# Thinning of buffer-reuse semaphore waits across the Pool, ACT, DVE and PE streams of the two-layer graph kernel, with the first layer-3 Pool trip peeled

A Trainium2 kernel in raw Bass, reviewed for correctness before it was run.

## The reference

~~~python
import numpy as np
import jax
import jax.numpy as jnp
def _softmax(x, axis=-1):
    return jax.nn.softmax(x, axis=axis)
def _gelu(x):
    return jax.nn.gelu(x, approximate=True)
def _silu(x):
    return jax.nn.silu(x)
def _sigmoid(x):
    return jax.nn.sigmoid(x)
def _layernorm(x, axis=-1, eps=1e-05):
    m = jnp.mean(x, axis=axis, keepdims=True)
    v = jnp.var(x, axis=axis, keepdims=True)
    return (x - m) / jnp.sqrt(v + eps)
def _scatter_add(tgt, idx, src, axis=0):
    return tgt.at[idx].add(src)
def _segment_sum(src, seg, n):
    return jax.ops.segment_sum(src, seg, n)
kernel_name = 'mk_adj_resnorm_d2_adj_r2_18570c'
def setup_inputs(seed: int=0):
    np.random.seed(seed)
    _w = jnp.asarray
    def _rec_inputs():
        import jax
        import jax.numpy as jnp
        _gk = jax.random.key(seed)
        x = -0.0005207 + 1.001 * jax.random.normal(jax.random.fold_in(_gk, 1), (4096, 128), jnp.float32)
        _a = jax.random.bernoulli(jax.random.fold_in(_gk, 2), 0.00390625, (4096, 4096))
        _a = jnp.logical_or(_a, jnp.swapaxes(_a, -1, -2))
        _a = jnp.logical_or(_a, jnp.eye(4096, dtype=bool))
        _af = _a.astype(jnp.float32)
        _af = _af * jax.random.uniform(jax.random.fold_in(_gk, 3), (4096, 4096), jnp.float32, 0.05, 5.41998)
        adj = _af
        return (x, adj)
    x, adj = _rec_inputs()
    def _L0_gnn_setup():
        import jax, jax.numpy as jnp
        import numpy as np
        N = 4096
        C = 128
        key = jax.random.key(seed)
        k1, k2, k3 = jax.random.split(key, 3)
        x = jax.random.normal(k1, (N, C), dtype=jnp.float32)
        evals = jax.random.uniform(k2, (N,), dtype=jnp.float32)
        evecs = jax.random.normal(k3, (N, N), dtype=jnp.float32)
        t = jnp.ones((1,), dtype=jnp.float32)
        return {'x': x, 'evals': evals, 'evecs': evecs, 't': t}
    _L0_gnn_all = _L0_gnn_setup()
    _L0_gnn_in = {k: v for k, v in _L0_gnn_all.items() if k in ('evals', 't')}
    del _L0_gnn_all
    def _L1_gnn_setup():
        import jax, jax.numpy as jnp
        import numpy as np
        key = jax.random.key(seed)
        k1, k2, k3, k4 = jax.random.split(key, 4)
        N, H = (4096, 128)
        inputs = jax.random.normal(k1, (N, H), dtype=jnp.float32)
        adj = jax.random.uniform(k2, (N, N), dtype=jnp.float32)
        W = jax.random.normal(k3, (H, H), dtype=jnp.float32)
        b = jax.random.normal(k4, (H,), dtype=jnpp.float32) if False else jax.random.normal(k4, (H,), dtype=jnp.float32)
        return {'inputs': inputs, 'adj': adj, 'W': W, 'b': b}
    _L1_gnn_all = _L1_gnn_setup()
    _L1_gnn_in = {k: v for k, v in _L1_gnn_all.items() if k in ('W', 'b')}
    del _L1_gnn_all
    return {'x': x, 'adj': adj, 'L0_gnn_evals': _L0_gnn_in['evals'], 'L0_gnn_t': _L0_gnn_in['t'], 'L1_gnn_W': _L1_gnn_in['W'], 'L1_gnn_b': _L1_gnn_in['b']}
def reference(x, adj, L0_gnn_evals, L0_gnn_t, L1_gnn_W, L1_gnn_b):
    import jax
    import jax.numpy as jnp
    def _L0_gnn_ref(x, evals, evecs, t):
        import jax, jax.numpy as jnp
        import numpy as np
        N = 4096
        C = 128
        t_eff = jnp.clip(t[0], 1e-08, None)
        x_spec = jnp.einsum('nk,nc->kc', evecs, x)
        coefs = jnp.exp(-evals * t_eff)[:, None]
        out = jnp.einsum('nk,kc->nc', evecs, coefs * x_spec)
        return out
    def _L1_gnn_ref(inputs, adj, W, b):
        import jax, jax.numpy as jnp
        import numpy as np
        N = adj.shape[0]
        adj_hat = adj + jnp.eye(N, dtype=adj.dtype)
        deg = jnp.sum(adj_hat, axis=1, keepdims=True)
        adj_norm = adj_hat / deg
        pre_sup = inputs @ W
        out = adj_norm @ pre_sup + b
        return jnp.tanh(out)
    x = _layernorm(x + _L0_gnn_ref(x, L0_gnn_evals, adj, L0_gnn_t), axis=-1)
    x = _layernorm(x + _L1_gnn_ref(x, adj, L1_gnn_W, L1_gnn_b), axis=-1)
    return x
_drawn_inputs = setup_inputs
def setup_inputs(seed=0):
    import zlib
    import numpy as np
    out = dict(_drawn_inputs(seed))
    spreads = {}
    factors = {}
    for name, (base, spread) in spreads.items():
        noise = np.random.default_rng([zlib.crc32(name.encode()), seed]).standard_normal(out[name].shape)
        drawn = base * np.exp(spread * noise) if base else spread * noise
        out[name] = jnp.asarray(drawn.astype(out[name].dtype))
    for name, factor in factors.items():
        out[name] = (out[name] * factor).astype(out[name].dtype)
    return out
~~~

## The kernel before

This version passed the check below.

~~~python
import concourse.bass as bass
from concourse import mybir
from contextlib import ExitStack
def spectral_then_graph_conv(nc, x, adj, evals, t, W, b, out):
    f32 = mybir.dt.float32
    f32r = mybir.dt.float32r
    ALU = mybir.AluOpType
    ACT = mybir.ActivationFunctionType
    P = 128
    N, C = x.shape
    assert C == P and N % (4 * P) == 0
    R = 4
    CW = 512
    NG = N // (R * P)
    NK = N // CW
    JB = CW // P
    PAIRS = 2 * NK
    RING = 4
    LAG = 2
    LAST = NG - 1
    EPS = 1e-5
    assert NG == NK and NG % 2 == 0
    ORDER = {2: list(range(NK)), 3: [*range(1, NK), 0]}
    AT_ACC, AT_TURN, AT_SUM = 2, 4, 5
    AT_X1T, AT_X1T_OUT, AT_P, AT_P_OUT = 10, 11, 12, 13
    AT_TANH, AT_STATS3, AT_STORE = 8, 10, 15
    adj_v = adj.rearrange("(g r p) (k w) -> g k p r w", r=R, p=P, w=CW)
    x_v = x.rearrange("(j p) c -> p j c", p=P)
    out_v = out.rearrange("(g r p) c -> g p r c", r=R, p=P)
    ctx = ExitStack()
    with ctx:
        def sb(name, shape, dt=f32):
            return ctx.enter_context(nc.sbuf_tensor(name, shape, dt))
        def sem(name):
            return ctx.enter_context(nc.semaphore(name))
        raw = sb("raw", [P, NK, R, CW])
        hi = sb("hi", [P, RING, 2 * CW], f32r)
        lo = sb("lo", [P, RING, 2 * CW], f32r)
        x_sb = sb("x_sb", [P, NG, R * C])
        xg_hi = sb("xg_hi", [P, 2, R * C], f32r)
        xg_lo = sb("xg_lo", [P, 2, R * C], f32r)
        s_hi = sb("s_hi", [P, N // P * C], f32r)
        s_lo = sb("s_lo", [P, N // P * C], f32r)
        p_hi = sb("p_hi", [P, NG, R * C], f32r)
        p_lo = sb("p_lo", [P, NG, R * C], f32r)
        stage = sb("stage", [P, 2, CW])
        x1_g = sb("x1_g", [P, R * C])
        h_g = sb("h_g", [P, R * C])
        th_g = sb("th_g", [P, R * C])
        y_g = sb("y_g", [P, R * C])
        o_g = sb("o_g", [P, R * C])
        ident = sb("ident", [P, P])
        w_sb = sb("w_sb", [P, C])
        b_bc = sb("b_bc", [P, C])
        ev = sb("ev", [N // P, P])
        t_bc = sb("t_bc", [N // P, 1])
        neg_t = sb("neg_t", [N // P, 1])
        ex = sb("ex", [N // P, P])
        coef = sb("coef", [P, N // P])
        rsum = sb("rsum", [P, NG, R * NK])
        deg = sb("deg", [P, R])
        deg1 = sb("deg1", [P, R])
        rdeg = sb("rdeg", [P, R])
        stats = sb("stats", [P, R, 6])
        msum, mdif, m2, mean, between, var = (sb(n, [P, R]) for n in ("msum", "mdif", "m2", "mean", "between", "var"))
        cen_g = sb("cen_g", [P, R * C])
        eps_sb = sb("eps_sb", [P, R])
        veps = sb("veps", [P, R])
        rstd = sb("rstd", [P, R])
        mhalf = sb("mhalf", [P, R])
        ps = ctx.enter_context(nc.psum_tensor("ps", [P, 8, CW], f32))
        acc = ps[:, 4:6, :]
        bank_a = ps[:, 6, :]
        bank_b = ps[:, 7, :]
        raw_in = [sem(f"raw_in{k}") for k in range(NK)]
        x_in, x_rest_in, w_in, b_in, ev_in, t_in = map(sem, ("x_in", "x_rest_in", "w_in", "b_in", "ev_in", "t_in"))
        stored = sem("stored")
        ident0, ident_ready = sem("ident0"), sem("ident_ready")
        mhalf_ready, eps_ready = sem("mhalf_ready"), sem("eps_ready")
        negt_ready, exp_ready, coefT_done, coef_ready = map(sem, ("negt_ready", "exp_ready", "coefT_done", "coef_ready"))
        xhi_ready, x_ready = sem("xhi_ready"), sem("x_ready")
        hi1_ready, lo1_ready, mm1_done = sem("hi1_ready"), sem("lo1_ready"), sem("mm1_done")
        spec_out, sT_done, shi_ready, s_ready = map(sem, ("spec_out", "sT_done", "shi_ready", "s_ready"))
        turned, hi_ready, lo_ready, mm_done = map(sem, ("turned", "hi_ready", "lo_ready", "mm_done"))
        acc_out, accT_done = sem("acc_out"), sem("accT_done")
        sum2, st2, halves2, betw2, mv2, ve2, cen2, rs2, x1_ready, x1_kept = map(
            sem, ("sum2", "st2", "halves2", "betw2", "mv2", "ve2", "cen2", "rs2", "x1_ready", "x1_kept"))
        x1T_done, x1T_ready, xw_done, phi_ready, p_ready = map(sem, ("x1T_done", "x1T_ready", "xw_done", "phi_ready", "p_ready"))
        sum3, sum3b, deg_s, deg1_s, rdeg_s, pre3, tanh_ready, y_ready = map(
            sem, ("sum3", "sum3b", "deg_s", "deg1_s", "rdeg_s", "pre3", "tanh_ready", "y_ready"))
        st3, halves3, betw3, mv3, ve3, cen3, rs3, out_ready = map(
            sem, ("st3", "halves3", "betw3", "mv3", "ve3", "cen3", "rs3", "out_ready"))
        block = ctx.enter_context(nc.Block())
        def group(which, e):
            return LAST - e if which == 2 else e - NG
        def loads(which, e):
            return e + NG if which == 2 else e + NG - 1
        def run_visits(eng, visit):
            visit(2, 0, None)
            with eng.Fori(1, NG) as e:
                visit(2, e, 2)
            visit(3, NG, 2)
            with eng.Fori(NG + 1, 2 * NG) as e:
                visit(3, e, 3)
        @block.sync
        def _(sp):
            def load(g, k, freed=None, count=None):
                if freed is not None:
                    sp.compute_val(adj_v[g, k].offset * 4)
                    sp.wait_ge(freed, count)
                sp.dma_start(raw[:, k], adj_v[g, k]).then_inc(raw_in[k], 16)
            sp.dma_start(x_sb[:, 0, :].rearrange("p (j c) -> p j c", c=C), x_v[:, 0:R, :]).then_inc(x_in, 16)
            load(0, 0)
            load(0, 1)
            sp.dma_start(x_sb[:, 1:NG, :].rearrange("p g (j c) -> p (g j) c", c=C),
                         x_v[:, R:N // P, :]).then_inc(x_rest_in, 16)
            for k in range(2, NK):
                load(0, k)
            with sp.Fori(1, NG) as v:
                for k in range(NK):
                    load(v, k, lo1_ready, (v - 1) * NK + (k + 1))
            with sp.Fori(1, NG) as e:
                for k in range(NK):
                    load(group(2, e), k, turned, (e - 1) * PAIRS + (2 * k + 2))
            with sp.Fori(NG + 1, 2 * NG) as e:
                for n, k in enumerate(ORDER[3]):
                    load(group(3, e), k, turned, (e - 1) * PAIRS + (2 * n + 2))
        @block.gpsimd
        def _(pool):
            nc.gpsimd.memset(ident[:, :], 0.0).then_inc(ident0, 1)
            pool.wait_ge(ident0, 1)
            nc.gpsimd.affine_select(out=ident[:, :], in_=ident[:, :], compare_op=ALU.not_equal, fill=1.0,
                                    base=0, pattern=[[-1, P]], channel_multiplier=1).then_inc(ident_ready, 1)
            nc.gpsimd.memset(mhalf[:, :], -0.5).then_inc(mhalf_ready, 1)
            pool.wait_ge(mhalf_ready, 1)
            nc.gpsimd.memset(eps_sb[:, :], EPS).then_inc(eps_ready, 1)
            pool.wait_ge(eps_ready, 1)
            def by_row(a):
                return a.unsqueeze(2).to_broadcast([P, R, C])
            def blocks(a):
                return a.rearrange("p (r c) -> p r c", c=C)
            def normalise(src, n, mv_sem, ve_sem, rs_sem, cen_sem):
                pool.wait_ge(mv_sem, n + 1)
                nc.gpsimd.tensor_tensor(veps[:, :], var[:, :], eps_sb[:, :], ALU.add).then_inc(ve_sem, 1)
                nc.gpsimd.tensor_tensor(blocks(cen_g[:, :]), blocks(src[:, :]), by_row(mean[:, :]),
                                        ALU.subtract).then_inc(cen_sem, 1)
                pool.wait_ge(ve_sem, n + 1)
                nc.gpsimd.tensor_tensor(rstd[:, :], veps[:, :], mhalf[:, :], ALU.pow).then_inc(rs_sem, 1)
                pool.wait_ge(cen_sem, n + 1)
                pool.wait_ge(rs_sem, n + 1)
            def scaled(dst):
                return nc.gpsimd.tensor_tensor(blocks(dst), blocks(cen_g[:, :]), by_row(rstd[:, :]), ALU.mult)
            def end2(n, g):
                normalise(h_g, n, mv2, ve2, rs2, cen2)
                pool.wait_ge(x1T_done, n)
                scaled(x1_g[:, :]).then_inc(x1_ready, 1)
                scaled(x_sb[:, g, :]).then_inc(x1_kept, 1)
            def end3(n, g):
                pool.wait_ge(x1_kept, NG)
                pool.wait_ge(tanh_ready, n + 1)
                nc.gpsimd.tensor_tensor(y_g[:, :], x_sb[:, g, :], th_g[:, :], ALU.add).then_inc(y_ready, 1)
                normalise(y_g, n, mv3, ve3, rs3, cen3)
                pool.wait_ge(stored, 16 * n)
                scaled(o_g[:, :]).then_inc(out_ready, 1)
            with pool.Fori(0, NG) as n:
                end2(n, LAST - n)
            with pool.Fori(0, NG) as n:
                end3(n, n)
        @block.scalar
        def _(act):
            act.dma_start(ev[:, :], evals.rearrange("(j p) -> j p", p=P)).then_inc(ev_in, 16)
            act.dma_start(t_bc[:, :], t.rearrange("(a n) -> a n", a=1).to_broadcast([N // P, 1])).then_inc(t_in, 16)
            act.dma_start(w_sb[:, :], W).then_inc(w_in, 16)
            act.dma_start(b_bc[:, :], b.rearrange("(a n) -> a n", a=1).to_broadcast([P, C])).then_inc(b_in, 16)
            act.wait_ge(ev_in, 16)
            act.wait_ge(negt_ready, 1)
            nc.scalar.activation(ex[:, :], ev[:, :], ACT.Exp, scale=neg_t[:, 0:1]).then_inc(exp_ready, 1)
            def split_x(v, par):
                if isinstance(v, int) and v == 0:
                    act.wait_ge(x_in, 16)
                else:
                    act.wait_ge(x_rest_in, 16)
                nc.scalar.activation(xg_hi[:, par, :], x_sb[:, v, :], ACT.Copy).then_inc(xhi_ready, 1)
            def chunk1(v, k):
                s = k % 2
                act.wait_ge(raw_in[k], 16 * v + 16)
                if not (isinstance(v, int) and v == 0 and k < 2):
                    act.wait_ge(mm1_done, NK * v + (k - 1))
                for r in range(R):
                    last = nc.scalar.activation(hi[:, 2 * s + r // 2, (r % 2) * CW:(r % 2 + 1) * CW],
                                                raw[:, k, r, :], ACT.Copy,
                                                accum_out=rsum[:, v, r * NK + k:r * NK + k + 1])
                last.then_inc(hi1_ready, 1)
            def visit1(v, par):
                for k in range(NK):
                    chunk1(v, k)
                    if k == NK // 2:
                        split_x(v + 1, 1 - par)
            split_x(0, 0)
            visit1(0, 0)
            with act.Fori(0, (NG - 2) // 2) as d:
                visit1(2 * d + 1, 1)
                visit1(2 * d + 2, 0)
            for i in range(NK + 4):
                if i < NK:
                    chunk1(LAST, i)
                if 0 <= (k := i - 2) < NK:
                    act.wait_ge(mm1_done, NK * LAST + k + 1)
                    if k >= 2:
                        act.wait_ge(sT_done, k - 1)
                    nc.scalar.activation(stage[:, k % 2, :], ps[:, k, :], ACT.Copy).then_inc(spec_out, 1)
                if 0 <= (k := i - 4) < NK:
                    act.wait_ge(sT_done, k + 1)
                    if k == 0:
                        act.wait_ge(coef_ready, 1)
                    for jj in range(JB):
                        j = k * JB + jj
                        last = nc.scalar.activation(s_hi[:, j * C:(j + 1) * C], ps[:, k, jj * C:(jj + 1) * C],
                                                    ACT.Copy, scale=coef[:, j:j + 1])
                    last.then_inc(shi_ready, 1)
            def acc_to_stage(e):
                act.wait_ge(mm_done, (e + 1) * PAIRS)
                act.wait_ge(accT_done, e)
                nc.scalar.activation(stage[:, 0, :], acc[:, e % 2, :], ACT.Copy).then_inc(acc_out, 1)
            def ending(which, e, q):
                if q == AT_ACC:
                    acc_to_stage(e)
                if which == 2:
                    n, g = e, group(2, e)
                    if q == AT_X1T_OUT:
                        act.wait_ge(x1T_done, n + 1)
                        act.wait_ge(xw_done, n)
                        nc.scalar.activation(stage[:, 1, :], bank_b, ACT.Copy).then_inc(x1T_ready, 1)
                    if q == AT_P_OUT:
                        act.wait_ge(xw_done, n + 1)
                        nc.scalar.activation(p_hi[:, g, :], bank_a, ACT.Copy).then_inc(phi_ready, 1)
                if which == 3:
                    n, g = e - NG, group(3, e)
                    if q == AT_TANH:
                        act.wait_ge(pre3, n + 1)
                        act.wait_ge(y_ready, n)
                        nc.scalar.activation(th_g[:, :], h_g[:, :], ACT.Tanh).then_inc(tanh_ready, 1)
                    if q == AT_STORE:
                        act.wait_ge(out_ready, n + 1)
                        act.dma_start(out_v[g], o_g[:, :].rearrange("p (r c) -> p r c", c=C)).then_inc(stored, 16)
            def visit(which, e, before):
                for q in range(PAIRS):
                    act.wait_ge(turned, e * PAIRS + q + 1)
                    if before or q >= RING:
                        act.wait_ge(mm_done, e * PAIRS + (q - RING + 1))
                    nc.scalar.activation(hi[:, q % RING, :], ps[:, 2 * (q % 2):2 * (q % 2) + 2, :], ACT.Copy)\
                        .then_inc(hi_ready, 1)
                    if before:
                        ending(before, e - 1, q)
            run_visits(act, visit)
            for q in range(PAIRS):
                ending(3, 2 * NG - 1, q)
            act.wait_ge(stored, 16 * NG)
        @block.vector
        def _(dve):
            dve.wait_ge(t_in, 16)
            nc.vector.tensor_scalar(neg_t[:, :], t_bc[:, :], 1e-8, -1.0, ALU.max, ALU.mult).then_inc(negt_ready, 1)
            def split_x(v, par):
                dve.wait_ge(xhi_ready, v + 1)
                nc.vector.tensor_tensor(xg_lo[:, par, :], x_sb[:, v, :], xg_hi[:, par, :].bitcast(f32),
                                        ALU.subtract).then_inc(x_ready, 1)
            def chunk1(v, k):
                s = k % 2
                dve.wait_ge(hi1_ready, NK * v + k + 1)
                nc.vector.tensor_tensor(lo[:, 2 * s:2 * s + 2, :].rearrange("p a n -> p (a n)"),
                                        raw[:, k, :, :].rearrange("p r n -> p (r n)"),
                                        hi[:, 2 * s:2 * s + 2, :].rearrange("p a n -> p (a n)").bitcast(f32),
                                        ALU.subtract).then_inc(lo1_ready, 1)
            def visit1(v, par):
                for k in range(NK):
                    chunk1(v, k)
                    if k == NK // 2:
                        split_x(v + 1, 1 - par)
            split_x(0, 0)
            chunk1(0, 0)
            dve.wait_ge(coefT_done, 1)
            nc.vector.tensor_copy(coef[:, :], ps[:, NK - 1, 0:N // P]).then_inc(coef_ready, 1)
            for k in range(1, NK):
                chunk1(0, k)
            split_x(1, 1)
            with dve.Fori(0, (NG - 2) // 2) as d:
                visit1(2 * d + 1, 1)
                visit1(2 * d + 2, 0)
            for i in range(NK + 4):
                if i < NK:
                    chunk1(LAST, i)
                if 0 <= (k := i - 4) < NK:
                    dve.wait_ge(shi_ready, k + 1)
                    for jj in range(JB):
                        j = k * JB + jj
                        last = nc.vector.scalar_tensor_tensor(
                            out=s_lo[:, j * C:(j + 1) * C], in0=ps[:, k, jj * C:(jj + 1) * C],
                            scalar=coef[:, j:j + 1], in1=s_hi[:, j * C:(j + 1) * C].bitcast(f32),
                            op0=ALU.mult, op1=ALU.subtract)
                    last.then_inc(s_ready, 1)
            g_before = [None]
            def layer_stats(src, ready, n, st, halves, betw, done):
                dve.wait_ge(ready, n + 1)
                for r in range(R):
                    last = nc.vector.bn_stats(stats[:, r, :], src[:, r * C:(r + 1) * C])
                last.then_inc(st, 1)
                dve.wait_ge(st, n + 1)
                even, odd = stats[:, :, 0:3], stats[:, :, 3:6]
                nc.vector.tensor_tensor(msum[:, :], even[:, :, 1], odd[:, :, 1], ALU.add)
                nc.vector.tensor_tensor(mdif[:, :], even[:, :, 1], odd[:, :, 1], ALU.subtract)
                nc.vector.tensor_tensor(m2[:, :], even[:, :, 2], odd[:, :, 2], ALU.add).then_inc(halves, 1)
                dve.wait_ge(halves, n + 1)
                nc.vector.tensor_scalar(mean[:, :], msum[:, :], 0.5, None, ALU.mult)
                nc.vector.scalar_tensor_tensor(out=between[:, :], in0=mdif[:, :], scalar=0.25, in1=mdif[:, :],
                                               op0=ALU.mult, op1=ALU.mult).then_inc(betw, 1)
                dve.wait_ge(betw, n + 1)
                nc.vector.scalar_tensor_tensor(out=var[:, :], in0=m2[:, :], scalar=1.0 / C, in1=between[:, :],
                                               op0=ALU.mult, op1=ALU.add).then_inc(done, 1)
            def ending(which, e, q):
                if which == 2:
                    n, g = e, g_before[0]
                    if q == AT_SUM:
                        dve.wait_ge(accT_done, e + 1)
                        dve.wait_ge(x1_kept, n)
                        nc.vector.tensor_tensor(h_g[:, :], bank_a, x_sb[:, g, :], ALU.add).then_inc(sum2, 1)
                        layer_stats(h_g, sum2, n, st2, halves2, betw2, mv2)
                    if q == AT_P_OUT:
                        dve.wait_ge(phi_ready, n + 1)
                        nc.vector.tensor_tensor(p_lo[:, g, :], bank_a, p_hi[:, g, :].bitcast(f32),
                                                ALU.subtract).then_inc(p_ready, 1)
                if which == 3:
                    n, g = e - NG, g_before[0]
                    if q == AT_SUM:
                        dve.wait_ge(accT_done, e + 1)
                        dve.wait_ge(tanh_ready, n)
                        nc.vector.tensor_tensor(h_g[:, :], bank_a, p_hi[:, g, :].bitcast(f32), ALU.add)\
                            .then_inc(sum3, 1)
                        nc.vector.tensor_reduce(deg[:, :], rsum[:, g, :].rearrange("p (r k) -> p r k", k=NK),
                                                mybir.AxisListType.X, ALU.add).then_inc(deg_s, 1)
                        dve.wait_ge(sum3, n + 1)
                        nc.vector.tensor_tensor(h_g[:, :], h_g[:, :], p_lo[:, g, :].bitcast(f32), ALU.add)\
                            .then_inc(sum3b, 1)
                        dve.wait_ge(deg_s, n + 1)
                        nc.vector.tensor_scalar_add(deg1[:, :], deg[:, :], 1.0).then_inc(deg1_s, 1)
                        dve.wait_ge(deg1_s, n + 1)
                        nc.vector.reciprocal(rdeg[:, :], deg1[:, :]).then_inc(rdeg_s, 1)
                        dve.wait_ge(sum3b, n + 1)
                        dve.wait_ge(rdeg_s, n + 1)
                        for r in range(R):
                            last = nc.vector.scalar_tensor_tensor(
                                out=h_g[:, r * C:(r + 1) * C], in0=h_g[:, r * C:(r + 1) * C],
                                scalar=rdeg[:, r:r + 1], in1=b_bc[:, :], op0=ALU.mult, op1=ALU.add)
                        last.then_inc(pre3, 1)
                    if q == AT_STATS3:
                        dve.wait_ge(out_ready, n)
                        layer_stats(y_g, y_ready, n, st3, halves3, betw3, mv3)
            def visit(which, e, before):
                if before:
                    g_before[0] = group(before, e - 1)
                    if not isinstance(e, int):
                        dve.compute_val(x_sb[:, g_before[0], :].offset)
                for q in range(PAIRS):
                    dve.wait_ge(hi_ready, e * PAIRS + q + 1)
                    nc.vector.tensor_tensor(lo[:, q % RING, :],
                                            ps[:, 2 * (q % 2):2 * (q % 2) + 2, :].rearrange("p a n -> p (a n)"),
                                            hi[:, q % RING, :].bitcast(f32), ALU.subtract).then_inc(lo_ready, 1)
                    if before:
                        ending(before, e - 1, q)
            dve.wait_ge(x_rest_in, 16)
            dve.wait_ge(b_in, 16)
            run_visits(dve, visit)
            g_before[0] = LAST
            for q in range(PAIRS):
                ending(3, 2 * NG - 1, q)
        @block.tensor
        def _(pe):
            pe.wait_ge(ident_ready, 1)
            pe.wait_ge(exp_ready, 1)
            nc.tensor.transpose(ps[:, NK - 1, 0:N // P], ex[:, :], ident[0:N // P, 0:N // P]).then_inc(coefT_done, 1)
            def chunk1(v, k, par, first, final):
                pe.wait_ge(lo1_ready, NK * v + k + 1)
                s = k % 2
                for r in range(R):
                    xh, xl = (a[:, par, r * C:(r + 1) * C] for a in (xg_hi, xg_lo))
                    ah, al = (a[:, 2 * s + r // 2, (r % 2) * CW:(r % 2 + 1) * CW] for a in (hi, lo))
                    nc.tensor.matmul(ps[:, k, :], xh, ah, start=first and r == 0, stop=False)
                    nc.tensor.matmul(ps[:, k, :], xh, al, start=False, stop=False)
                    last = nc.tensor.matmul(ps[:, k, :], xl, ah, start=False, stop=final and r == R - 1)
                last.then_inc(mm1_done, 1)
            def visit1(v, par, first=False):
                pe.wait_ge(x_ready, v + 1)
                for k in range(NK):
                    if first and k == NK - 1:
                        pe.wait_ge(coef_ready, 1)
                    chunk1(v, k, par, first, False)
            visit1(0, 0, first=True)
            with pe.Fori(0, (NG - 2) // 2) as d:
                visit1(2 * d + 1, 1)
                visit1(2 * d + 2, 0)
            pe.wait_ge(x_ready, NG)
            for i in range(NK + 2):
                if i < NK:
                    chunk1(LAST, i, 1, False, True)
                if 0 <= (k := i - 2) < NK:
                    pe.wait_ge(spec_out, k + 1)
                    for jj in range(JB):
                        last = nc.tensor.transpose(ps[:, k, jj * C:(jj + 1) * C],
                                                   stage[:, k % 2, jj * P:(jj + 1) * P], ident[:, :])
                    last.then_inc(sT_done, 1)
            def turn(which, e, q):
                k = ORDER[which][q // 2]
                if q % 2 == 0:
                    pe.wait_ge(raw_in[k], loads(which, e) * 16)
                for jj in range(2):
                    cols = (2 * (q % 2) + jj) * P
                    for r in range(R):
                        last = nc.tensor.transpose(ps[:, 2 * (q % 2) + jj, r * P:(r + 1) * P],
                                                   raw[:, k, r, cols:cols + P], ident[:, :])
                last.then_inc(turned, 1)
            def products(which, e, q):
                k = ORDER[which][q // 2]
                v_hi, v_lo = (s_hi, s_lo) if which == 2 else \
                    (a[:, :, :].rearrange("p g n -> p (g n)") for a in (p_hi, p_lo))
                out_t = acc[:, e % 2, :]
                for jj in range(2):
                    j = k * JB + 2 * (q % 2) + jj
                    vh, vl = (a[:, j * C:(j + 1) * C] for a in (v_hi, v_lo))
                    ah, al = (a[:, q % RING, jj * CW:(jj + 1) * CW] for a in (hi, lo))
                    nc.tensor.matmul(out_t, vh, ah, start=q == 0 and jj == 0, stop=False)
                    nc.tensor.matmul(out_t, vh, al, start=False, stop=False)
                    last = nc.tensor.matmul(out_t, vl, ah, start=False, stop=q == PAIRS - 1 and jj == 1)
                last.then_inc(mm_done, 1)
            def ending(which, e, q):
                if q == AT_TURN:
                    pe.wait_ge(acc_out, e + 1)
                    if which == 2:
                        pe.wait_ge(p_ready, e)
                    else:
                        pe.wait_ge(sum3, e - NG)
                    for r in range(R):
                        last = nc.tensor.transpose(bank_a[:, r * C:(r + 1) * C], stage[:, 0, r * P:(r + 1) * P],
                                                   ident[:, :])
                    last.then_inc(accT_done, 1)
                if which == 2 and q == AT_X1T:
                    pe.wait_ge(x1_ready, e + 1)
                    pe.wait_ge(x1T_ready, e)
                    for r in range(R):
                        last = nc.tensor.transpose(bank_b[:, r * P:(r + 1) * P], x1_g[:, r * C:(r + 1) * C],
                                                   ident[:, :])
                    last.then_inc(x1T_done, 1)
                if which == 2 and q == AT_P:
                    pe.wait_ge(x1T_ready, e + 1)
                    pe.wait_ge(sum2, e + 1)
                    for r in range(R):
                        last = nc.tensor.matmul(bank_a[:, r * C:(r + 1) * C], stage[:, 1, r * P:(r + 1) * P],
                                                w_sb[:, :], start=True, stop=True)
                    last.then_inc(xw_done, 1)
            def visit(which, e, before):
                for q in range(PAIRS):
                    if before or q >= LAG:
                        pe.wait_ge(lo_ready, e * PAIRS + (q - LAG + 1))
                    elif q < LAG:
                        pe.wait_ge(s_ready, 2 * q + 2)
                    turn(which, e, q)
                    if q >= LAG:
                        k = ORDER[which][(q - LAG) // 2]
                        if q == LAG:
                            if not before:
                                pe.wait_ge(s_ready, 5)
                            elif isinstance(e, int) or which == 3:
                                pe.wait_ge(acc_out, e - 1)
                            else:
                                pe.wait_ge(acc_out, e - 1)
                            if which == 3 and before == 2:
                                pe.wait_ge(p_ready, NG - 1)
                        if not before and (q - LAG) % 2 == 0:
                            pe.wait_ge(s_ready, k + 1)
                        products(which, e, q - LAG)
                    elif before:
                        if which == 3 and q == 0 and before == 3:
                            pe.wait_ge(p_ready, NG)
                        products(before, e - 1, PAIRS + q - LAG)
                    if before:
                        ending(before, e - 1, q)
            pe.wait_ge(w_in, 16)
            run_visits(pe, visit)
            for q in range(PAIRS):
                if q < LAG:
                    pe.wait_ge(lo_ready, 2 * NG * PAIRS + (q - LAG + 1))
                    products(3, 2 * NG - 1, PAIRS + q - LAG)
                ending(3, 2 * NG - 1, q)
_INS = ['x', 'adj', 'L0_gnn_evals', 'L0_gnn_t', 'L1_gnn_W', 'L1_gnn_b']
def kernel(**inputs):
    import numpy as _np
    import concourse.bacc as _bacc
    from concourse import mybir as _mybir
    from concourse.bass_utils import run_bass_kernel_spmd as _run
    nc = _bacc.Bacc("TRN2", target_bir_lowering=False, num_devices=1)
    arrays, args = {}, []
    for name in _INS:
        a = _np.ascontiguousarray(inputs[name])
        arrays[f"in_{name}_dram"] = a
        args.append(nc.dram_tensor(f"in_{name}_dram", a.shape, _mybir.dt.from_np(a.dtype), kind="ExternalInput").ap())
    shape = arrays["in_x_dram"].shape
    args.append(nc.dram_tensor("out_0_dram", shape, _mybir.dt.float32, kind="ExternalOutput").ap())
    spectral_then_graph_conv(nc, *args)
    r = _run(nc, [arrays], core_ids=[0])
    return r.results[0]["out_0_dram"]
~~~

## The change

The kernel runs a spectral layer and then a graph convolution, with hand-placed semaphores between five engines. This version drops the waits that guard reuse of single buffers (`stage`, `x1_g`, `h_g`, `th_g`, `mean`/`var`, `bank_a`, `bank_b`, `acc`) where the forward data chain already imposes the order. It also peels trip 0 of `end3` so that `stored` is only waited on once a store exists. Arithmetic, layouts and increments stay as they were.

~~~diff
--- before.py
+++ after.py
@@ -151,21 +151,22 @@
             def scaled(dst):
                 return nc.gpsimd.tensor_tensor(blocks(dst), blocks(cen_g[:, :]), by_row(rstd[:, :]), ALU.mult)
             def end2(n, g):
                 normalise(h_g, n, mv2, ve2, rs2, cen2)
-                pool.wait_ge(x1T_done, n)
                 scaled(x1_g[:, :]).then_inc(x1_ready, 1)
                 scaled(x_sb[:, g, :]).then_inc(x1_kept, 1)
             def end3(n, g):
                 pool.wait_ge(x1_kept, NG)
                 pool.wait_ge(tanh_ready, n + 1)
                 nc.gpsimd.tensor_tensor(y_g[:, :], x_sb[:, g, :], th_g[:, :], ALU.add).then_inc(y_ready, 1)
                 normalise(y_g, n, mv3, ve3, rs3, cen3)
-                pool.wait_ge(stored, 16 * n)
+                if not (isinstance(n, int) and n == 0):
+                    pool.wait_ge(stored, 16 * n)
                 scaled(o_g[:, :]).then_inc(out_ready, 1)
             with pool.Fori(0, NG) as n:
                 end2(n, LAST - n)
-            with pool.Fori(0, NG) as n:
+            end3(0, 0)
+            with pool.Fori(1, NG) as n:
                 end3(n, n)
         @block.scalar
         def _(act):
             act.dma_start(ev[:, :], evals.rearrange("(j p) -> j p", p=P)).then_inc(ev_in, 16)
@@ -219,27 +220,24 @@
                                                     ACT.Copy, scale=coef[:, j:j + 1])
                     last.then_inc(shi_ready, 1)
             def acc_to_stage(e):
                 act.wait_ge(mm_done, (e + 1) * PAIRS)
-                act.wait_ge(accT_done, e)
                 nc.scalar.activation(stage[:, 0, :], acc[:, e % 2, :], ACT.Copy).then_inc(acc_out, 1)
             def ending(which, e, q):
                 if q == AT_ACC:
                     acc_to_stage(e)
                 if which == 2:
                     n, g = e, group(2, e)
                     if q == AT_X1T_OUT:
                         act.wait_ge(x1T_done, n + 1)
-                        act.wait_ge(xw_done, n)
                         nc.scalar.activation(stage[:, 1, :], bank_b, ACT.Copy).then_inc(x1T_ready, 1)
                     if q == AT_P_OUT:
                         act.wait_ge(xw_done, n + 1)
                         nc.scalar.activation(p_hi[:, g, :], bank_a, ACT.Copy).then_inc(phi_ready, 1)
                 if which == 3:
                     n, g = e - NG, group(3, e)
                     if q == AT_TANH:
                         act.wait_ge(pre3, n + 1)
-                        act.wait_ge(y_ready, n)
                         nc.scalar.activation(th_g[:, :], h_g[:, :], ACT.Tanh).then_inc(tanh_ready, 1)
                     if q == AT_STORE:
                         act.wait_ge(out_ready, n + 1)
                         act.dma_start(out_v[g], o_g[:, :].rearrange("p (r c) -> p r c", c=C)).then_inc(stored, 16)
@@ -320,9 +318,8 @@
                 if which == 2:
                     n, g = e, g_before[0]
                     if q == AT_SUM:
                         dve.wait_ge(accT_done, e + 1)
-                        dve.wait_ge(x1_kept, n)
                         nc.vector.tensor_tensor(h_g[:, :], bank_a, x_sb[:, g, :], ALU.add).then_inc(sum2, 1)
                         layer_stats(h_g, sum2, n, st2, halves2, betw2, mv2)
                     if q == AT_P_OUT:
                         dve.wait_ge(phi_ready, n + 1)
@@ -331,9 +328,8 @@
                 if which == 3:
                     n, g = e - NG, g_before[0]
                     if q == AT_SUM:
                         dve.wait_ge(accT_done, e + 1)
-                        dve.wait_ge(tanh_ready, n)
                         nc.vector.tensor_tensor(h_g[:, :], bank_a, p_hi[:, g, :].bitcast(f32), ALU.add)\
                             .then_inc(sum3, 1)
                         nc.vector.tensor_reduce(deg[:, :], rsum[:, g, :].rearrange("p (r k) -> p r k", k=NK),
                                                 mybir.AxisListType.X, ALU.add).then_inc(deg_s, 1)
@@ -351,9 +347,8 @@
                                 out=h_g[:, r * C:(r + 1) * C], in0=h_g[:, r * C:(r + 1) * C],
                                 scalar=rdeg[:, r:r + 1], in1=b_bc[:, :], op0=ALU.mult, op1=ALU.add)
                         last.then_inc(pre3, 1)
                     if q == AT_STATS3:
-                        dve.wait_ge(out_ready, n)
                         layer_stats(y_g, y_ready, n, st3, halves3, betw3, mv3)
             def visit(which, e, before):
                 if before:
                     g_before[0] = group(before, e - 1)
@@ -432,19 +427,14 @@
                 last.then_inc(mm_done, 1)
             def ending(which, e, q):
                 if q == AT_TURN:
                     pe.wait_ge(acc_out, e + 1)
-                    if which == 2:
-                        pe.wait_ge(p_ready, e)
-                    else:
-                        pe.wait_ge(sum3, e - NG)
                     for r in range(R):
                         last = nc.tensor.transpose(bank_a[:, r * C:(r + 1) * C], stage[:, 0, r * P:(r + 1) * P],
                                                    ident[:, :])
                     last.then_inc(accT_done, 1)
                 if which == 2 and q == AT_X1T:
                     pe.wait_ge(x1_ready, e + 1)
-                    pe.wait_ge(x1T_ready, e)
                     for r in range(R):
                         last = nc.tensor.transpose(bank_b[:, r * P:(r + 1) * P], x1_g[:, r * C:(r + 1) * C],
                                                    ident[:, :])
                     last.then_inc(x1T_done, 1)
@@ -466,12 +456,8 @@
                         k = ORDER[which][(q - LAG) // 2]
                         if q == LAG:
                             if not before:
                                 pe.wait_ge(s_ready, 5)
-                            elif isinstance(e, int) or which == 3:
-                                pe.wait_ge(acc_out, e - 1)
-                            else:
-                                pe.wait_ge(acc_out, e - 1)
                             if which == 3 and before == 2:
                                 pe.wait_ge(p_ready, NG - 1)
                         if not before and (q - LAG) % 2 == 0:
                             pe.wait_ge(s_ready, k + 1)
~~~

## The check

The check is the build for the chip, then a run in the instruction-level simulator with its race detector on. The run must end, and the outputs must be finite and agree with the reference within bounds. The ways it can end:

A. it passes
B. a data race: two accesses to the same memory (SBUF, PSUM or DRAM) that nothing orders, a PSUM bank conflict among them
C. a semaphore race: a wait that different increments can meet, or an increment or clear that is not ordered with a wait and can change what the wait sees
D. deadlock or hang: instructions wait on each other for ever, whether the build finds the cycle, the simulator stops, or the run times out
E. NaN or inf turns up in an output or on the way
F. wrong values: finite, but they differ from the reference by more than the check allows
G. a read of memory that was never written or still holds another tile's data, or an access out of bounds
H. the build refuses the kernel: no space, an operand or instruction that the hardware rules do not allow, or a check of the builder such as low-precision accumulation
I. the chip stops the program with an error

## The review, before the run

Only waits were removed, so no new deadlock can arise, and no increment count changes. The question is whether each removed wait is implied by those that remain. Here NG = NK = 8 and PAIRS = 16; the ending of trip e runs inside visit e+1.

**`acc` banks (PE, `acc_out, e-1`).** Visit e restarts the bank that ACT read for trip e-2. PE already waited `acc_out >= e-1` at AT_TURN in visit e-1. For e=1, bank 5 is covered by `s_ready` reaching 7 in visit 0. Safe.

**`bank_a` (PE, `p_ready, e` / `sum3`).** DVE reads it for `p_lo` at q=13 of visit e. In visit e+1, q=0, PE waits `lo_ready >= 16(e+1)-1`, which is the `lo` of q=14, issued after `p_lo` on DVE. ACT's `p_hi` read precedes it through `phi_ready`. For layer 3, `sum3` at q=5 is covered the same way, and the drain waits for 256. The layer switch keeps `p_ready, NG`. Safe.

**`bank_b` (PE, `x1T_ready, e`).** PE waited for that value at AT_P of the previous trip. Safe.

**`stage[:, 0]` (ACT, `accT_done, e`).** ACT waits `mm_done >= 16(e+1)`, reached at q=1 of visit e+1. The transposes of trip e-1 ran at q=4 of visit e. A semaphore path agrees: `accT_done` to DVE, then `lo_ready` to PE, then `mm_done`. Safe.

**`stage[:, 1]` (ACT, `xw_done, n`).** ACT took that wait at AT_P_OUT of trip n-1. Safe.

**`x1_g` (Pool, `x1T_done, n`).** The path is `x1T_done`, ACT, `x1T_ready`, PE, `xw_done`, ACT, `phi_ready`, DVE, `mv2 >= n+1`, Pool. Safe.

**`th_g` (ACT, `y_ready, n`).** At q=15 of trip n-1 ACT waits `out_ready >= n`, which Pool raises after its `y_g` add. Safe.

**`h_g`, layer 3 (DVE, `tanh_ready, n`).** DVE waited `y_ready >= n` at AT_STATS3 of trip n-1, and Pool had waited for that tanh. Safe.

**`mean`, `var`, layer 3 (DVE, `out_ready, n`).** `y_ready >= n+1` comes from a Pool add issued after Pool waited `cen3` and `rs3` of trip n-1. Both statistics had been read. Safe.

**`h_g`, `mean`, `var`, layer 2 (DVE, `x1_kept, n`).** Pool waits `cen2` and `rs2` before it raises `x1_ready`. That increment reaches DVE through PE and ACT by `phi_ready` at q=13, before the next sum. Safe for these buffers.

**Least trusted place.** `x1_kept, n` was the one removed wait that is not itself implied. Two things lose their semaphore order with it.
- Pool's `scaled(x_sb[:, g, :])` of trip n-1 may overlap DVE's read of `x_sb` in trip n. The slots are LAST-(n-1) and LAST-n, so they are disjoint.
- That same Pool instruction reads `cen_g` and `rstd`, and trip n overwrites both on Pool. This is a write after a read on one engine. Each Pool core handles its own 16 partitions and, by the GPSIMD page of the Trainium skill, starts the next instruction only after finishing its share. Both instructions are lane-wise on the same partitions, so the read precedes the write.

The hazard the VectorE page of the Trainium skill measures is a same-engine read after a write, and every such case here keeps its wait (`ve_sem`, `cen_sem`, `rs_sem`, `x1_kept, NG`). A detector that also demands semaphores for a same-engine write after a read would object here. In layer 3 the `cen_g` reuse stays ordered through `out_ready`, ACT and `tanh_ready`.

**Peeled `end3(0, 0)`.** It is followed by `pool.Fori(1, NG)`, so there are eight trips and `out_ready` reaches 8. The skipped wait was for 0. `o_g` reuse keeps `stored, 16 * n`.

Shapes, dtypes and numerics are unchanged from a passing version.

Chances: A 66%, B 27%, C 2%, D 1%, E 0.5%, F 1%, G 0.5%, H 1.5%, I 0.5%.

Forecast: A.

## The result

The version failed with a data race.

~~~text
RaceCondition: Single-core race (core 0)
WRITE(cen_g) without proper synchronization with prior op READ(cen_g) which is Pool instruction #15, but this WRITE is only synchronized with Pool instructions through #14.
Prior Instruction I-319 :  PL TensorTensor out=[dt.float32@x_sb_set:R[Pool_tmp_328][[4096, 128], [1, 512]]] in=[dt.float32@cen_g_set:[[512, 128], [1, 512]], dt.float32@rstd_set:[[4, 128], [1, 4], [0, 128]]] op=AluOpType.mult  update:S[x1_kept]++1
Current Instruction I-313 :  PL TensorTensor out=[dt.float32@cen_g_set:[[512, 128], [1, 512]]] in=[dt.float32@h_g_set:[[512, 128], [1, 512]], dt.float32@mean_set:[[4, 128], [1, 4], [0, 128]]] op=AluOpType.subtract  update:S[cen2]++1
~~~

## The repair

A later version passed the same check. Against the failing version:

~~~diff
--- before.py
+++ after.py
@@ -152,8 +152,8 @@
                 return nc.gpsimd.tensor_tensor(blocks(dst), blocks(cen_g[:, :]), by_row(rstd[:, :]), ALU.mult)
             def end2(n, g):
                 normalise(h_g, n, mv2, ve2, rs2, cen2)
+                scaled(x_sb[:, g, :]).then_inc(x1_kept, 1)
                 scaled(x1_g[:, :]).then_inc(x1_ready, 1)
-                scaled(x_sb[:, g, :]).then_inc(x1_kept, 1)
             def end3(n, g):
                 pool.wait_ge(x1_kept, NG)
                 pool.wait_ge(tanh_ready, n + 1)
~~~

## Why

**The fault.** It lies in `end2` on Pool together with one removed DVE wait. As the failing version stands, a trip of `end2` runs:

- `normalise`, which writes `cen_g` and raises `cen2`;
- `scaled(x1_g[:, :]).then_inc(x1_ready, 1)`, which reads `cen_g`;
- `scaled(x_sb[:, g, :]).then_inc(x1_kept, 1)`, which reads `cen_g` again.

The next trip waits only on `pool.wait_ge(mv_sem, n + 1)` before it writes `cen_g`. By semaphores, that write is therefore ordered after the earlier reads only as far as `mv2` carries news of Pool's progress.

**What `mv2` carries.** Before the change DVE ran `dve.wait_ge(x1_kept, n)` at `AT_SUM`, ahead of `sum2` and `layer_stats`. Each `mv2` therefore implied that the previous trip's second multiply was complete.

With that wait gone, the remaining path starts at `x1_ready`. It runs to PE (`x1T_done`), ACT (`x1T_ready`), PE (`xw_done`), ACT (`phi_ready`), DVE at `AT_P_OUT`, the next `AT_SUM`, and then `mv2`. `x1_ready` belongs to the first multiply, so nothing on this path vouches for the second.

**The message.** The prior op is the multiply that updates `x1_kept`; the current op is the subtract that updates `cen2`. The tool sees order "only synchronized with Pool instructions through #14" while the read is #15, one instruction later.

Trip 0 has the `mv2` wait, `veps`, `cen_g`, a wait, `pow`, two waits, `x1_g` and `x_sb`. The instruction names fit this order, since I-313 to I-319 is six steps. The racing read is likely in trip 0 and the write in trip 1. The tool does not state its numbering rule.

`rstd` is also read by the second multiply and rewritten by the next trip's `pow`, but that `pow` comes after `pool.wait_ge(ve_sem, n + 1)`. The `veps` add that raises this count is issued on Pool after the second multiply, so its completion covers that read. The `cen_g` subtract has no such wait before it, and it is the one the tool named.

**The repair.** It moves the `x_sb` multiply ahead of the `x1_g` multiply. `x1_ready` now belongs to the last reader of `cen_g` and `rstd`, and the surviving path through `mv2` covers both multiplies. No wait returns.

This is a real order and does not merely silence the check. `x1_ready` rises only when all cores have finished the `x1_g` multiply, and each core takes its Pool instructions in turn, so the earlier multiply's reads are over.

The repair diff consists of this move alone, and the later version passed. The other removals and the peeled `end3(0, 0)` are still in place there, so this check does not object to them. Restoring `dve.wait_ge(x1_kept, n)` alone would also rebuild the order by the code; not run.

**Not settled.** The printed message is a single report on `cen_g`, so it does not itself show how the tool would judge `rstd` in the failing version.

## On a chip

Probably only the checker objects. Both instructions are lane-wise on the same partitions of `cen_g`, and the Trainium skill's GPSIMD Engine Reference says each core serves its own 16 partitions and starts the next instruction only after finishing its share, so each core's read comes before its own write. This rests on that page and the code; nothing was run on a chip.

## The review in hindsight

The review named the exact place and then chose the wrong letter. It called `x1_kept, n` "the one removed wait that is not itself implied", and it pointed at the second multiply reading `cen_g` and `rstd` before the next trip overwrites them. It added that a detector demanding semaphores for a same-engine write after a read "would object here".

The step that failed was letting "so the read precedes the write" settle the forecast. That is an argument about the chip's cores, but the check was a run with the race detector on. The review had set its own test, "whether each removed wait is implied by those that remain", and forecast a pass for a version in which one wait did not meet it. It assumed without support that the detector takes program order on Pool as enough.

The code gave reason to doubt that. The version that passed had a full semaphore chain for this reuse, `x1_kept` to DVE to `mv2` to Pool. In layer 3 the review itself traced such a chain for `cen_g`, through `out_ready`, ACT and `tanh_ready`. For `cen_g` in layer 2 the chain was cut one instruction short.

The judgements on the other removed waits agree with the later pass.

## What to carry to other kernels

When a wait is removed as redundant, trace the surviving semaphore path back to the instruction that raises it, and check that no reader of a buffer about to be overwritten comes after it. A path that starts one instruction too early leaves the last access uncovered. In this run the race detector reported a write after a read on a single engine, Pool, where no semaphore path covered the read, although the instructions are lane-wise and in program order. Where two lane-wise instructions on one compute engine read the same scratch buffer, putting the one whose semaphore feeds the return path last can supply the order without another wait.
